# A change to a kernel

A Trainium2 kernel in Tile. Each change is traced through the code before it is run; then its result is given, and at the end why.

## The inputs

From the reference program:

~~~python
kernel_name = 'mk_gnn_resnorm_d2_gnn_r16_06e600'
~~~

The reference program's inputs, by name, type and shape:

~~~text
x: float32 [3125, 128]
src: int32 [100000]
dst: int32 [100000]
L0_gnn_W_self1: float32 [128, 128]
L0_gnn_W_neigh1: float32 [128, 128]
L0_gnn_b1: float32 [128]
L0_gnn_W_self2: float32 [128, 128]
L0_gnn_W_neigh2: float32 [128, 128]
L0_gnn_b2: float32 [128]
L1_gnn_W_pre0: float32 [256, 128]
L1_gnn_b_pre0: float32 [128]
L1_gnn_W_post0: float32 [1664, 128]
L1_gnn_b_post0: float32 [128]
L1_gnn_W_lin0: float32 [128, 128]
L1_gnn_b_lin0: float32 [128]
L1_gnn_ln_w0: float32 [128]
L1_gnn_ln_b0: float32 [128]
L1_gnn_W_pre1: float32 [256, 128]
L1_gnn_b_pre1: float32 [128]
L1_gnn_W_post1: float32 [1664, 128]
L1_gnn_b_post1: float32 [128]
L1_gnn_W_lin1: float32 [128, 128]
L1_gnn_b_lin1: float32 [128]
L1_gnn_ln_w1: float32 [128]
L1_gnn_ln_b1: float32 [128]
~~~

## The kernel

This version passes the check below. Parts that the changes do not touch are left out, as marked.

~~~python
import heapq
from contextlib import ExitStack
import numpy as np
import concourse.bass as bass
import concourse.tile as tile
from concourse import mybir
from concourse._compat import with_exitstack
F32 = mybir.dt.float32
F16 = mybir.dt.float16
BF16 = mybir.dt.bfloat16
F8 = mybir.dt.float8e4
I32 = mybir.dt.int32
I16 = mybir.dt.int16
AF = mybir.ActivationFunctionType
OP = mybir.AluOpType
AX = mybir.AxisListType
PS = bass.MemoryType.PSUM
N = 3125
E = 100000
F = 128
P = 128
NT = 25
TP = 125
LP = N - (NT - 1) * P
GN = 5
NB = 5
RUN = 256
BLK = 800
EL = 64
CAP = 40
CC = CAP + 3
KS = (40, 23, 21, 20, 19, 18, 17, 17, 16, 16, 15, 15, 14, 14, 13, 13, 12, 12, 12, 11, 11, 10, 9, 8, 7)
GC = 10
EU = 32
LOW = -60000.0
ROOT = 11.3138
MAGIC = 12582912.0
def flat(ap, offset, dims):
    return bass.AP(tensor=ap.tensor, offset=ap.offset + offset, ap=dims)
def free(ap):
    n = 1
    for s in ap.shape[1:]:
        n *= s
    return n
class Timeline:
    def __init__(self):
        self.heap, self.n, self.now, self.t, self.loaded, self.last, self.cold = [], 0, 0.0, 0.0, 0.0, None, 3.4
        self.free, self.used, self.parked, self.events = {}, {}, {}, {}
        self.log = []
    def op(self, engine, name, a, k):
        out = k["out"] if "out" in k else a[0]
        if "dma" in name:
            if "indirect" in name:
                cost, delay = 1.05, 3.0
            else:
                cost, delay = 0.46, 1.8 + out.size() * 4 / 360e3
                engine = "dge"
# ... lines 58 to 67 left out
        if engine == "pe":
            cost = 0.01 + n * 0.00042 * (4 if name == "matmul" and src[1].dtype == F32 else 1)
        elif engine == "act":
            cost = 0.06 + max(n, free(src[0])) * 0.00083 + (0.05 if "scale" in k and hasattr(k["scale"], "shape") else 0)
        elif engine == "dve":
            n = max(n, free(src[0])) if src else n
# ... lines 74 to 85 left out
    def engine(self, key, eng):
        class Engine:
            def __getattr__(_, name):
                method = getattr(eng, name)
                def call(*a, **k):
                    r = method(*a, **k)
                    self.op(key, name, a, k)
                    return r
                return call
        return Engine()
    def push(self, at, gen):
        self.n += 1
        heapq.heappush(self.heap, (at, self.n, gen))
    def add(self, gen, at=None):
        self.push(max(self.t, self.loaded) if at is None else at, gen)
    def take(self, key, most):
        if self.used.get(key, 0) >= most or self.parked.get(key):
            yield key
        else:
            self.used[key] = self.used.get(key, 0) + 1
    def give(self, *keys):
        for key in keys:
            if self.parked.get(key):
                self.push(self.t, self.parked[key].pop(0))
            else:
                self.used[key] -= 1
    def set(self, *event, at=None):
        self.events[event] = self.t if at is None else at
        for gen in self.parked.pop(event, []):
            self.push(self.events[event], gen)
    def wait(self, *event):
        if event not in self.events:
            yield event
        elif self.events[event] > self.t:
            yield self.events[event] - self.t
    def run(self, until=None):
        while self.heap and (until is None or until not in self.events):
# ... lines 123 to 131 left out
        assert until is None or until in self.events, (until, self.parked)
        assert until is not None or not any(self.parked.values()), self.parked
@with_exitstack
def tile_gnn(ctx: ExitStack, tc: tile.TileContext, I, out, dbg=None):
# ... lines 136 to 138 left out
    tl = Timeline()
    pe, act, dve, pool_, dma = (tl.engine(k, e) for k, e in (("pe", nc.tensor), ("act", nc.scalar), ("dve", nc.vector),
                                                            ("pool", nc.gpsimd), ("sp", nc.sync)))
    def pool(name, bufs=1, space=None, stack=ctx, side=None):
        kw = {} if space is None else {"space": space}
        if space in (None, PS):
            kw["reuse_waits"] = "tile"
        if side is not None:
            kw["side"] = side
        return stack.enter_context(tc.tile_pool(name=name, bufs=bufs, **kw))
    def tt(o, a, b, op):
        dve.tensor_tensor(o, a, b, op=op)
    def ts(o, a, s1, op0, s2=None, op1=None):
        if op1 is None:
            dve.tensor_scalar(o, a, s1, None, op0=op0)
        else:
            dve.tensor_scalar(o, a, s1, s2, op0=op0, op1=op1)
    def stt(o, a, s, b, op0, op1):
        dve.scalar_tensor_tensor(o, a, s, b, op0=op0, op1=op1)
    def at(ap):
        return bass.IndirectOffsetOnAxis(ap=ap, axis=0)
    def scatter(o, index, v, before):
        pool_.memset(spacer, 0.0)
        st = pool_.indirect_dma_start(out=o, out_offset=at(index), in_=v, in_offset=None)
        for b in before:
            tc.declare_no_dep(st.ins, b.ins, reason="other rows")
        before.append(st)
    def after(reader, scatters):
        for b in scatters:
            tc.add_manual_dep(reader.ins, b.ins.name,
                              mybir.DependencyInfo(mybir.DependencyClass.Sync, mybir.DependencyReason.DATA),
                              reason="rows of every scatter")
    def rows(t):
        return slice(t * TP, (t + 1) * TP)
    def row(ap):
        return ap.rearrange("(o f) -> o f", o=1)
# ... lines 175 to 179 left out
    wk = pool("wkS", 2, stack=sage2_, side="right")
    s1p = pool("s1p", stack=sage1_, side="right")
    oh = pool("oh", 3, stack=sage1_, side="right")
    A = pool("big", stack=bigx).tile([P, NT, N + 3], F8, name="A")
# ... lines 184 to 187 left out
    start = keep.tile([TP, NT], F32, name="start")
    deg = keep.tile([TP, NT], F32, name="deg")
    degc = keep.tile([TP, NT], F32, name="degc")
    rdeg = keep.tile([TP, NT], F32, name="rdeg")
    rdegx = keep.tile([TP, NT], F32, name="rdegx")
    rdegh = keep.tile([TP, NT], F32, name="rdegh")
    offk = keep.tile([TP, NT], F32, name="offk")
    stci = keep.tile([TP, NT], I32, name="stci")
    flg = const.tile([P, 8], F32, name="flg")
    ell = s2p.tile([TP, EL, NT], I16, name="ell")
    elr_ = s2p.tile([TP, EL * NT // 2], I32, name="elr")
    elr = elr_[:, :10 * EL].rearrange("p (b g k) -> p b g k", b=2, g=5)
    hp = s2p.tile([TP, 2, NT, F], F16, name="hp")
    xp = s2p.tile([TP, 2, NT, F], F16, name="xp")
    Bsb = [s2p.tile([P, 13, P], F8, name=f"Bs{i}") for i in range(3)]
    xT = s1p.tile([F, N], F32, name="xT")
    S2 = [s1p.tile([P, TP, 2, 2, 2], BF16, name="S2", bufs=3) for t in range(NB)]
    nD = [dram.tile([2, TP, GN], F32, name=f"nD{t}") for t in range(NB)]
    oD = [dram.tile([TP, F], F32, name=f"oD{t}") for t in range(NT)]
    BD = [dram.tile([P, NT * P], F8, name=f"BD{t}") for t in range(NT)]
    jp = ep.tile([P, P], I32, name="jp", bufs=1)
    th = const.tile([TP, NB], F32, name="th")
    thm = const.tile([TP, NB], F32, name="thm")
    iotaB = const.tile([P, P], BF16, name="iotaB")
    kth = const.tile([TP, GN + 1], F32, name="kth")
    cnt = const.tile([TP, CAP + 1], F32, name="cnt")
    pidx = ep.tile([P, 1], I32, name="pidx", bufs=1)
    kk = const.tile([TP, EL], F32, name="kk")
    ones = const.tile([P, P], F32, name="ones")
    ident = const.tile([P, P], F32, name="ident")
    identB = const.tile([P, P], BF16, name="identB")
    eps = const.tile([P, 1], F32, name="eps")
    spacer = const.tile([1, 1], F32, name="spacer")
    tri = const.tile([P, P], BF16, name="tri")
    onesB = const.tile([TP, TP], BF16, name="onesB")
    lowB = const.tile([TP, TP], BF16, name="lowB")
    onerow = const.tile([P, 1], F32, name="onerow")
    def iota(o, pattern, base=0, step=0):
        pool_.iota(o, pattern=pattern, base=base, channel_multiplier=step, allow_small_or_imprecise_dtypes=True)
# ... lines 227 to 253 left out
    nxt = ep.tile([TP, 1], I32, name="nxt", bufs=1)
    blk = ep.tile([TP, NB], F32, name="blk", bufs=1)
    blki = ep.tile([TP, NB], I32, name="blki", bufs=1)
    gs = ep.tile([TP, NB], F32, name="gs", bufs=1)
    gsi = ep.tile([TP, NB], I32, name="gsi", bufs=1)
    runs = {}
    def everywhere(v, o, op, k=P, name="ps1"):
        diag = ep.tile([TP, TP], F32, name="diag")
        ts(diag, ident[:TP, :TP], v, OP.mult)
        yield from tl.take("pd", 1)
        ps = psM.tile([P, TP], F32, name="pd")
        pe.matmul(ps[:k], ones[:TP, :k], diag, start=True, stop=True)
        op(o, ps[:k])
        tl.give("pd")
    def index():
        dstP = ep.tile([TP, BLK], I32, name="rowt", bufs=1)
# ... lines 270 to 272 left out
        samp = ep.tile([TP, 1], F32, name="samp", bufs=1)
        dve.tensor_copy(samp, dstP[:, 0:1])
        lt = ep.tile([TP, max(BLK, NB * TP)], BF16, name="junk", bufs=1)[:, :NB * TP].rearrange("p (b q) -> p b q", q=TP)
# ... lines 276 to 281 left out
        for t in range(NB):
            c = slice(t, t + 1)
            r = ep.tile([TP, BLK], I32, name="rowt", bufs=1)
            pool_.indirect_dma_start(out=r, out_offset=None, in_=dstrows, in_offset=at(blki[:, c]))
            yield 1.0
            junk = ep.tile([TP, max(BLK, NB * TP)], BF16, name="junk", bufs=1)[:, :BLK]
            sg = ep.tile([TP, 1], F32, name="sg")
# ... lines 289 to 296 left out
            for nm in ("dst", "src"):
                v = ep.tile([TP, RUN], I32, name="run_" + nm)
# ... lines 299 to 303 left out
        dstP = ep.tile([TP, BLK], I32, name="rowt", bufs=1)
# ... lines 305 to 307 left out
        v = ep.tile([TP, max(BLK, NB * TP)], BF16, name="junk", bufs=1)[:, :BLK]
# ... lines 309 to 312 left out
    def keys(t):
        dstR, srcR = runs.pop(t)
        e = [TP, RUN]
        dloc = ep.tile(e, F32, name="dloc")
        ts(dloc, dstR, th[:, t:t + 1], OP.subtract)
        hi = ep.tile(e, F32, name="hi", bufs=1)
        ts(hi, srcR, -62.0, OP.add, 0.008, OP.mult)
        ts(hi, hi, MAGIC, OP.add, -MAGIC, OP.add)
        lo = ep.tile(e, BF16, name="lo")
        stt(lo, hi, -125.0, srcR, OP.mult, OP.add)
        bad = ep.tile(e, F32, name="bad", bufs=1)
# ... lines 324 to 326 left out
        key = ep.tile(e, BF16, name="key")
# ... lines 328 to 331 left out
        pk = psM.tile([P, 4, P], BF16, name="pd")
# ... lines 333 to 340 left out
        sgn = ep.tile([TP, GN + 1], F32, name="sgn")
        junk = ep.tile([TP, RUN], BF16, name="junk2", bufs=1)
# ... lines 343 to 345 left out
        nd = ep.tile([TP, 2, GN], F32, name="nd")
# ... lines 347 to 353 left out
        nr = ep.tile([GN, 2, TP], F32, name="nr")
# ... lines 355 to 357 left out
        pn = psM.tile([TP, 2, GN], F32, name="pd")
# ... lines 359 to 380 left out
        w = wk.tile(d, F32, name="ew1", bufs=1)
        v = wk.tile(d, F32, name="ew2", bufs=1)
# ... lines 383 to 388 left out
    def pow2(bound, name):
        b = const.tile([P, 1], F32, name=name + "_b")
        ts(b, bound, 1e-25, OP.max, 1e25, OP.min)
        u = const.tile([P, 1], I32, name=name + "_u")
        ts(u, b.bitcast(I32), 23, OP.logical_shift_right)
        s = const.tile([P, 1], F32, name=name + "_s")
        v = const.tile([P, 1], I32, name=name + "_v")
        ts(v, u, -1.0, OP.mult, 268.0, OP.add)
        ts(s.bitcast(I32), v, 23, OP.logical_shift_left)
        r = const.tile([P, 1], F32, name=name + "_r")
# ... lines 399 to 401 left out
    def colnorm(w, name, pn):
        sq = wk.tile([P, F], F32, name="sq", bufs=3)
        act.square(sq, w)
        pe.matmul(pn, ones, sq, start=True, stop=True)
        m = const.tile([P, 1], F32, name=name + "_m")
        dve.tensor_reduce(m, pn, axis=AX.X, op=OP.max)
        act.sqrt(m, m)
        return m
    W, brow = {}, {}
    for n in ("L0_gnn_W_self1", "L0_gnn_W_neigh1", "L0_gnn_W_self2", "L0_gnn_W_neigh2"):
        W[n] = s2p.tile([F, F], F32, name=n)
    for n in ("L0_gnn_b1", "L0_gnn_b2"):
        brow[n] = s2p.tile([1, F], F32, name=n)
    sx, sh = [], []
    xv = I["x"].rearrange("(s p) f -> p s f", p=TP)
    def load_x(c):
        x = ep.tile([TP, 5, F], F32, name="x_sb")
        for a, b in ((0, 112), (112, TP)):
            dma.dma_start(x[a:b], xv[a:b, c * 5:(c + 1) * 5])
        return x
    def scales():
        xm = ep.tile([TP, 5], F32, name="xm", bufs=1)
# ... lines 424 to 428 left out
        bb = ep.tile([P, F], F32, name="bb", bufs=1)
# ... lines 430 to 436 left out
        xm1 = ep.tile([TP, 1], F32, name="xm1", bufs=1)
        dve.tensor_reduce(xm1, xm, axis=AX.X, op=OP.max)
        xmax = const.tile([P, 1], F32, name="xmax")
# ... lines 440 to 446 left out
        for k in ("L0_gnn_W_self1", "L0_gnn_W_neigh1"):
            yield from tl.take("pd", 1)
            pn = psM.tile([P, F], F32, name="pd")
# ... lines 450 to 452 left out
        hb = const.tile([P, 1], F32, name="hb")
        tt(hb, nrm[0], nrm[1], OP.add)
        ts(hb, hb, ROOT, OP.mult)
        bm = const.tile([P, 1], F32, name="bm")
# ... lines 457 to 460 left out
    def split_x(c):
# ... lines 462 to 469 left out
        for j0, m in ((0, 4), (4, 1)):
            yield from tl.take("pd", 1)
            px = psM.tile([F, 4, TP], F32, name="pd")
# ... lines 473 to 479 left out
    def build():
        for b in range(NT * NB):
# ... lines 482 to 484 left out
            o = oh.tile([P, 20, P], BF16, name="o")
# ... lines 486 to 494 left out
    def columns(b, o):
        yield from tl.take("pa", 2)
        pa = psA.tile([P, 5, P], F32, name="pa")
# ... lines 498 to 507 left out
    def sage_agg(c, tab, pg, then, name):
        tiles = list(range(c * 4, min(c * 4 + 4, NT)))
        n = len(tiles) * TP
        for s in range(NT):
            for q in range(2):
                pe.matmul(pg[:, :n], tab[:, q, s], A[:TP, s, c * 500:c * 500 + n],
                          start=s == 0 and q == 0, stop=s == NT - 1 and q == 1)
            yield
        g = wk.tile([F, 500], F32, name="aggT")
        act.copy(g[:, :n], pg[:, :n])
        tl.give("pg")
        tl.set(name, c)
        for j, t in enumerate(tiles):
            yield from then(g[:, rows(j)], t)
        tl.give("aggT")
    def sage1():
        for c in range(5):
            yield from tl.wait("xp", c)
        for c in range(7):
            yield from tl.wait("A", min(20 * (c + 1), 125) - 1)
            yield from tl.wait("deg", min(c * 4 + 3, NT - 1) // 5)
            yield from tl.take("aggT", 2)
            yield from tl.take("pg", 1)
            tl.add(sage_agg(c, xp, psM.tile([F, 500], F32, name="pg"), sage1_post, "agg1"))
            yield from tl.wait("agg1", c)
    def sage1_post(g, t):
        yield from tl.take("p1", 1)
        p1 = psM.tile([TP, F], F32, name="p1")
# ... lines 536 to 538 left out
        p2 = psM.tile([TP, F], F32, name="p2")
        pe.matmul(p2, g, W["L0_gnn_W_neigh1"], start=True, stop=True)
        yield
        o2 = wk.tile([P, F], F32, name="z", bufs=3)[:TP]
# ... lines 543 to 546 left out
        h = wk.tile([P, F], F32, name="x1", bufs=3)[:TP]
# ... lines 548 to 551 left out
    def sage1_self2(h, t):
        act.activation(hp[:, 0, t], h, AF.Copy, scale=sh[0][:TP, 0:1])
        yield from tl.take("p2", 1)
        p3 = psM.tile([F, TP], F32, name="p2")
        pe.transpose(p3, h, ident[:TP, :TP])
        yield
        hT = wk.tile([P, F], F32, name="xTt", bufs=3)[:, :TP]
# ... lines 559 to 563 left out
        p4 = psM.tile([TP, F], F32, name="p1")
# ... lines 565 to 568 left out
        o1 = wk.tile([P, F], F32, name="o1", bufs=3)[:TP]
# ... lines 570 to 574 left out
    iD = dram.tile([NT * P, CC], I32, name="iD")
    rank = keep.tile([TP, NT], I32, name="rank")
    six = keep.tile([P, NT, CC], I32, name="six")
    kmax = keep.tile([P, NT], F32, name="kmax")
# ... lines 579 to 594 left out
    def order():
# ... lines 596 to 623 left out
        rc = keep.tile([TP, NT], F32, name="rc")
        dve.tensor_reduce(rc, other.rearrange("p k t -> p t k"), axis=AX.X, op=OP.add)
        yield
        sv0 = keep.tile([TP, 1, NT], I16, name="sv0")
# ... lines 628 to 649 left out
        for o, m in ((tot, onesB), (pre, lowB)):
            for t0 in range(0, NT, 12):
                n = min(12, NT - t0)
                yield from tl.take("pd", 1)
                pr = psd["pd"].tile([TP, 12 * (CAP + 1)], F32, name="pd")
# ... lines 655 to 658 left out
        run = keep.tile([TP, 2, CAP + 1], F32, name="run")
# ... lines 660 to 673 left out
        zi = keep.tile([NT * P - N, CC], I32, name="zi")
# ... lines 675 to 685 left out
    sent = {"i": [], "x": [], "o": []}
    def make_B():
        k = 0
        for t in range(NT):
            yield from tl.wait("A", t * 5 + 4)
            for s0, s1 in ((0, 13), (13, NT)):
                yield from tl.take("B", 1)
                a = wk.tile([P, 13, TP], F8, name="As")
# ... lines 694 to 697 left out
                for s in range(s0, s1, 4):
                    n = min(4, s1 - s)
                    yield from tl.take("pd", 1)
                    pd = psd["pd"].tile([P, 4, TP], F32, name="pd")
# ... lines 702 to 716 left out
    def first():
        for b in range(NB):
            yield from tl.wait("ell", b)
        for t in range(NT):
            yield from tl.wait("hp", t)
        yield from tl.wait("sorted")
        yield from tl.take("B", 1)
        tl.set("first")
# ... lines 725 to 730 left out
    fast = ExitStack()
    wtp = pool("wtp", stack=fast)
    T = wtp.tile([P, 2, NT, 3 * F], F16, name="T")
    WX = [wtp.tile([F, 3 * F], F32, name=f"WX{l}") for l in range(2)]
    WF = wtp.tile([F, 4, 3, F], F32, name="WF")
    bX = [wtp.tile([1, 2 * F], F32, name=f"bX{l}") for l in range(2)]
    lnw = [wtp.tile([P, F], F32, name=f"lnw{l}") for l in range(2)]
    lnb = [wtp.tile([P, F], F32, name=f"lnb{l}") for l in range(2)]
    wpx = ExitStack()
    wpp = pool("wpp", 1, stack=wpx)
    psc = ExitStack()
    psC = pool("psC", 1, PS, stack=psc)
# ... lines 743 to 745 left out
    xD = [dram.tile([N, F], F32, name=f"xD{l}") for l in range(2)]
    gD = [dram.tile([N, 7 * F], F32, name="gD0"), dram.tile([N, 4 * F], F32, name="gD1")]
    wD = [[dram.tile([F, 3 * F], F32, name=f"wxD{l}"), dram.tile([F, 12 * F], F32, name=f"wfD{l}"),
           dram.tile([1, 2 * F], F32, name=f"bxD{l}")] for l in range(2)]
    has = keep.tile([TP, NT], F32, name="has")
    avg = const.tile([P, 1], F32, name="avg")
    ravg = const.tile([P, 1], F32, name="ravg")
    nrm, sT = [], [None, None]
    def lowest():
        low = wpp.tile([1, 2, 2 * F], F16, name="low")
        pool_.memset(low[:, 0], LOW)
        pool_.memset(low[:, 1], 0.0)
        for q in range(2):
            dma.dma_start(T[TP:TP + 1, q, :, F:], low[:, q:q + 1].to_broadcast([1, NT, 2 * F]))
        yield
    def logs():
        ts(has, deg, 0.0, OP.is_gt)
        lg = keep.tile([TP, NT], F32, name="lg")
        lgs = keep.tile([TP, 2], F32, name="lgs")
# ... lines 765 to 767 left out
        psL = psC.tile([P, 2], F32, name="pd")
# ... lines 769 to 776 left out
    def weights():
        for l in range(2):
# ... lines 779 to 782 left out
            wl = wpp.tile([F, F], F32, name="wl")
            dma.dma_start(wl, I[f"L1_gnn_W_lin{l}"])
            bpo = wpp.tile([F, 1], F32, name="bpo")
            dma.dma_start(bpo, I[f"L1_gnn_b_post{l}"].rearrange("(f o) -> f o", o=1))
            bl = wpp.tile([1, F], F32, name="bl")
# ... lines 788 to 792 left out
            pw = psC.tile([F, 4, F], F32, name="pw")
            nrm.append(colnorm(wx[:, 2 * F:], f"n3{l}", pw[:, 0]))
            tl.give("pw")
            tb = const.tile([P, 1], F32, name=f"tb{l}")
            if l == 0:
                ts(tb, nrm[0], ROOT, OP.mult)
            else:
                junk = wk.tile([P, F], F32, name="sq", bufs=3)
                tb2 = const.tile([P, 1], F32, name="tb2")
# ... lines 802 to 809 left out
            for b0 in range(0, 13, 4):
                n = min(4, 13 - b0)
                wp = wpp.tile([F, 4, F], F32, name="wp")
# ... lines 813 to 815 left out
                pw = psC.tile([F, 4, F], F32, name="pw")
# ... lines 817 to 819 left out
                wt = wpp.tile([F, 4, F], F32, name="wt")
# ... lines 821 to 824 left out
                pw = psC.tile([F, 4, F], F32, name="pw")
# ... lines 826 to 828 left out
                for j in range(n):
                    b = b0 + j
                    o = wx[:, F:2 * F] if b == 0 else wf[:, (0, 2, 3, 1)[(b - 1) % 4], (b - 1) // 4]
                    act.copy(o, pw[:, j])
                tl.give("pw")
                yield
                if b0 == 0:
                    yield from tl.take("pw", 1)
                    pw = psC.tile([F, 4, F], F32, name="pw")
# ... lines 838 to 847 left out
    def sage2():
        for c in range(7):
            yield from tl.take("aggT", 2)
            yield from tl.take("pg", 2)
            tl.add(sage_agg(c, hp, psC.tile([F, 500], F32, name="pg", bufs=2), sage2_post, "agg2"))
            yield from tl.wait("agg2", c)
    def layernorm(z, o, w, b, wk, n=P):
        st = wk.tile([P, 6], F32, name="bn", bufs=4)[:n]
        dve.bn_stats(st, z)
        mv = wk.tile([P, 2], F32, name="mv", bufs=4)[:n]
        dve.bn_aggr(mv, st)
        yield
        sd = wk.tile([P, 1], F32, name="sd", bufs=4)[:n]
        act.activation(sd, mv[:, 1:2], AF.Sqrt, bias=eps[:n, 0:1])
        yield
        dve.reciprocal(sd, sd)
        if w is None:
            ts(o, z, mv[:, 0:1], OP.subtract, sd[:, 0:1], OP.mult)
        else:
            stt(o, z, mv[:, 0:1], w, OP.subtract, OP.mult)
            stt(o, o, sd[:, 0:1], b, OP.mult, OP.add)
    def sage2_post(g, t):
        yield from tl.take("z", 3)
        o1 = wk.tile([P, F], F32, name="o1", bufs=3)[:TP]
        dma.dma_start(o1, oD[t])
        yield
        yield from tl.take("p2", 1)
        p2 = psC.tile([TP, F], F32, name="p2")
        pe.matmul(p2, g, W["L0_gnn_W_neigh2"], start=True, stop=True)
        z = wk.tile([P, F], F32, name="z", bufs=3)[:TP]
        stt(z, p2, rdegh[:, t:t + 1], o1, OP.mult, OP.add)
        tl.give("p2")
        tl.add(table0(z, t))
    def table0(z, t):
        x1 = wk.tile([P, F], F32, name="x1", bufs=3)[:TP]
        yield from layernorm(z, x1, None, None, wk, TP)
        if "x1" in dbg:
            dma.dma_start(dbg["x1"][rows(t)], x1)
        dma.dma_start(gD[0][rows(t), 6 * F:], x1)
        yield
        yield from tl.wait("WX", 0)
        yield from tl.take("pT", 1)
        pT = psC.tile([F, TP], F32, name="pT")
        pe.transpose(pT, x1, ident[:TP, :TP])
        yield
        xTt = wk.tile([P, F], F32, name="xTt", bufs=3)[:, :TP]
        act.copy(xTt, pT)
        tl.give("pT")
        yield
        yield from tl.take("pc", 1)
        pc = psC.tile([TP, 3 * F], F32, name="pc")
        pe.matmul(pc, xTt, WX[0], start=True, stop=False)
# ... lines 900 to 902 left out
        xs = wk.tile([P, F], F32, name="xs", bufs=3)[:TP]
        act.activation(xs, xj, AF.Copy, scale=sT[0][0][:TP, 0:1])
        dma.dma_start(xD[0][rows(t)], xs)
        cp = wk.tile([P, 2 * F], F32, name="cp", bufs=3)[:TP]
# ... lines 907 to 913 left out
    def fill(xs, s0, n, wk, bufs):
        t = slice(s0, s0 + n)
        sq = wk.tile([P, n, F], F32, name="sq", bufs=bufs)[:TP]
# ... lines 917 to 927 left out
    def second():
        for t in range(NT):
            yield from tl.wait("T", t)
        yield from tl.wait("weights")
        yield from tl.wait("six")
        yield from tl.wait("BD", NT - 1)
        tl.set("second")
    for g in (lowest(), logs(), weights(), sage2(), second()):
        tl.add(g, tl.now)
    tl.run(("second",))
# ... lines 938 to 940 left out
    gp = pool("gp", 3, stack=fast)
    bp = pool("bp", 2, stack=fast)
    wk = pool("wk", 2, stack=fast)
    psB = pool("psB", 2, PS, stack=fast)
    psS = pool("psS", 1, PS, stack=fast)
    psQ = pool("psQ", 1, PS, stack=fast)
    rD = [dram.tile([P, 2 * F], F32, name=f"rD{i}") for i in range(NT)]
    sD = [dram.tile([P, 3 * F], F32, name=f"sD{i}") for i in range(NT)]
    fint = keep.tile([P, 1], I32, name="fint")
    hasS = keep.tile([P, NT], F32, name="hasS")
    ampS = keep.tile([P, NT], F32, name="ampS")
    attS = keep.tile([P, NT], F32, name="attS")
    def scalars():
        kov = keep.tile([P, NT], F32, name="kov")
        tt(kov, six[:, :, CAP], kmax, OP.is_gt)
        dve.tensor_reduce(flg[:, 4:5], kov, axis=AX.X, op=OP.max)
        fsum = keep.tile([P, 1], F32, name="fsum")
        dve.tensor_reduce(fsum, flg, axis=AX.X, op=OP.add)
        yield from tl.take("pt", 1)
        psF = psQ.tile([P, 1], F32, name="pt")
        pe.matmul(psF, ones, fsum, start=True, stop=True)
        ts(fint, psF, 1.0, OP.min)
        tl.give("pt")
        yield
        dve.tensor_copy(attS, six[:, :, CAP + 2])
        ts(hasS, attS, 0.0, OP.is_gt)
        ts(attS, attS, 1.0, OP.max)
# ... lines 968 to 975 left out
    def layer(l):
        si = sT[l][1]
        f1 = keep.tile([TP, NT], F32, name=f"f1_{l}")
        f2 = keep.tile([TP, NT], F32, name=f"f2_{l}")
        f3 = keep.tile([P, NT], F32, name=f"f3_{l}")
        f3n = keep.tile([P, NT], F32, name=f"f3n_{l}")
        def factors():
            ts(f1, rdeg, si[:TP, 0:1], OP.mult)
            ts(f2, f1, si[:TP, 0:1], OP.mult, 65536.0, OP.mult)
            yield from tl.wait("scalars")
            ts(f3, hasS, si[:, 0:1], OP.mult)
            ts(f3n, f3, -1.0, OP.mult)
            tl.set(l, "factors")
        def rows_B():
            for t in range(NT):
                yield from tl.wait("BD", t)
                yield from tl.take("Bt", 2)
                b = bp.tile([P, NT * P], F8, name="Bt")
                dma.dma_start(b, BD[t])
                st["B", t] = b
                tl.set(l, "Bt", t)
                yield 0
        def tiles():
            for s in range(NT):
                yield from tl.wait(l, "T", s)
            for t in range(NT):
# ... lines 1002 to 1004 left out
                m = wk.tile([P, 4, F], F32, name="m")
                acc = [bp.tile([P, 4, 2 * F], F32, name=f"acc{k}", bufs=1) for k in range(2)]
                for s0 in range(0, NT, 4):
                    n = min(4, NT - s0)
                    yield from tl.take("pb", 2)
                    pb = psB.tile([P, 4, 2 * F], F32, name="pb")
# ... lines 1011 to 1018 left out
                    if s0 == 0:
                        yield from tl.take("ps", 1)
                        ps = psS.tile([P, 2 * F], F32, name="ps")
# ... lines 1022 to 1028 left out
            tl.set(l, "tiles")
        def most(s0, n, pb, accs, m):
            acc = accs[s0 // 4 % 2]
            if s0 < 8:
# ... lines 1033 to 1042 left out
        def moments(t, ps, m):
            e2 = wk.tile([P, 2, F], F32, name="e2")[:TP]
# ... lines 1045 to 1056 left out
        def gathers():
            for i in range(NT):
                k0 = 0
                parts = -(-KS[i] // GC)
                for c in range(parts):
                    n = -(-(KS[i] - k0) // (parts - c))
                    yield from tl.take("g", 3)
                    g = gp.tile([P, GC, F], F32, name="g")
                    for k in range(n):
                        q = pool_.indirect_dma_start(out=g[:, k, :], out_offset=None, in_=xD[l],
                                                     in_offset=at(six[:, i, k0 + k:k0 + k + 1]))
                        if l and i == k0 == k == 0:
                            after(q, sent["x"])
                    k0 += n
                    tl.add(reduce(i, c, parts, g, n))
                    yield -3.0
        def reduce(i, c, parts, g, n):
            if c == 0:
                st["r", i] = wk.tile([P, 2, F], F32, name="r")
            r = st["r", i]
            o = r if c == 0 else wk.tile([P, 2, F], F32, name="r2", bufs=1)
            v = g[:, :n].rearrange("p k f -> p f k")
# ... lines 1079 to 1083 left out
            if c == parts - 1:
                dma.dma_start(rD[i], st.pop(("r", i)).rearrange("p a f -> p (a f)"))
                tl.add(tail(i), tl.stored)
            yield
        def loads():
            for t in range(NT):
                yield from tl.wait(l, "g", t)
            w = 7 * F if l == 0 else 4 * F
            for i in range(NT):
                yield from tl.take("v", 5)
                if i % 5 < 3:
                    v = wk.tile([P, 7 * F], F32, name="v", bufs=3)
                else:
                    v = bp.tile([P, 4, 2 * F], F32, name=f"acc{i % 5 - 3}", bufs=1).rearrange("p a f -> p (a f)")[:, :7 * F]
                pool_.indirect_dma_start(out=v[:, :w], out_offset=None, in_=gD[l],
                                         in_offset=at(six[:, i, CAP + 1:CAP + 2]))
                if l:
                    dma.dma_start(v[:, w:], sD[i])
                st["v", i] = v
                tl.set(l, "v", i, at=tl.loaded)
                yield -3.0
        def tail(i):
            yield from tl.wait(l, "v", i)
            yield from tl.wait(l, "factors")
            yield from tl.take("tail", 4)
            v = st.pop(("v", i))
            u = wk.tile([P, 2, F], F32, name="u", bufs=4)
            dma.dma_start(u.rearrange("p a f -> p (a f)"), rD[i])
# ... lines 1112 to 1117 left out
            tt(v[:, :F], v[:, :F], c, OP.add)
            if l == 0 and "st" in dbg:
                dma.dma_start(dbg["st"][i][:, :2 * F], v[:, :2 * F])
                dma.dma_start(dbg["st"][i][:, 2 * F:], u_)
                dma.dma_start(dbg["six"][i], six[:, i])
            yield
            yield from tl.take("pt", 1)
            pt = psQ.tile([F, 4, P], F32, name="pt")
            for j, a in enumerate((v[:, :F], v[:, F:2 * F], u[:, 0], u[:, 1])):
                pe.transpose(pt[:, j], a, ident)
            yield
            yield from tl.take("mt", 2)
            mt = wk.tile([F, 4, P], F32, name="mt")
            act.copy(mt, pt)
            tl.give("pt")
            yield
            yield from tl.wait("WF", l)
            yield from tl.take("pq", 2)
            pq = psQ.tile([P, 3, F], F32, name="pq", bufs=2)
            for j in range(4):
                pe.matmul(pq.rearrange("p a f -> p (a f)"), mt[:, j], WF[:, j].rearrange("k a f -> k (a f)"),
                          start=j == 0, stop=j == 3)
                yield
            tl.give("mt")
            y = wk.tile([P, F], F32, name="y", bufs=4)
            stt(y, pq[:, 1], ampS[:, i:i + 1], base, OP.mult, OP.add)
            stt(y, pq[:, 2], attS[:, i:i + 1], y, OP.mult, OP.add)
            tt(y, pq[:, 0], y, OP.add)
            tl.give("pq")
            if i == NT - 1:
                tl.set(l, "projected")
            h = wk.tile([P, F], F32, name="h", bufs=4)
            yield from layernorm(y, h, lnw[l], lnb[l], wk)
            n = P if i < NT - 1 else LP
            if l:
                tt(y, h, res, OP.add)
                yield
                z = wk.tile([P, F], F32, name="z", bufs=4)
                yield from layernorm(y, z, None, None, wk)
                scatter(out, six[:n, i, CAP + 1:CAP + 2], z[:n], sent["o"])
                tl.give("tail", "v")
                return
            stt(h, h, 0.0, res, OP.max, OP.add)
# ... lines 1161 to 1163 left out
            yield from tl.take("pt", 1)
            pT = psQ.tile([F, P], F32, name="pt")
            pe.transpose(pT, h, ident)
            yield
            hT = wk.tile([F, P], F32, name="hT", bufs=4)
            act.copy(hT, pT)
            tl.give("pt")
            tt(res, res, h, OP.add)
            yield
            yield from tl.take("pq", 2)
            pc = psQ.tile([P, 3 * F], F32, name="pq", bufs=2)
            pe.matmul(pc, hT, WX[1], start=True, stop=False)
            pe.matmul(pc[:, :2 * F], ones[:1, :], bX[1], start=False, stop=True)
            yield
            act.activation(y, pc[:, 2 * F:], AF.Copy, scale=sT[1][0][:, 0:1])
            scatter(xD[1], six[:n, i, CAP + 1:CAP + 2], y[:n], sent["x"])
            tl.set("x", i, at=tl.stored)
            act.activation(c, pc[:, :F], AF.Copy, scale=hasS[:, i:i + 1])
            act.copy(base, pc[:, F:2 * F])
            tl.give("pq")
            dma.dma_start(sD[i], v[:, 4 * F:])
            tl.give("tail", "v")
        st = {}
        for g in (factors(), rows_B(), tiles(), gathers(), loads()):
            tl.add(g)
    def next_table():
# ... lines 1190 to 1195 left out
        yield from tl.wait(0, "tiles")
        tl.add(second_layer())
        for c in range(5):
            yield from tl.take("g", 3)
            g = gp.tile([P, GC, F], F32, name="g")
            xs = g[:TP, :5]
            q = dma.dma_start(xs, xv1[:, c * 5:(c + 1) * 5])
            if c == 0:
                after(q, sent["x"])
            yield
            sq = g[:TP, 5:10]
# ... lines 1207 to 1219 left out
    def second_layer():
        layer(1)
        yield
# ... lines 1223 to 1235 left out
        general(tc, I, out, dict(ones=ones, ident=ident, eps=eps, wD=wD))
def general(tc, I, out, C):
    nc = tc.nc
    def tt(o, a, b, op):
        nc.vector.tensor_tensor(o, a, b, op=op)
    def ts(o, a, s1, op0, s2=None, op1=None):
        if op1 is None:
            nc.vector.tensor_scalar(o, a, s1, None, op0=op0)
        else:
            nc.vector.tensor_scalar(o, a, s1, s2, op0=op0, op1=op1)
    def stt(o, a, s, b, op0, op1):
        nc.vector.scalar_tensor_tensor(o, a, s, b, op0=op0, op1=op1)
    ones, ident = C["ones"], C["ident"]
    with ExitStack() as ctx:
        gb = ctx.enter_context(tc.tile_pool(name="gb", bufs=1))
        gw = ctx.enter_context(tc.tile_pool(name="gw", bufs=2))
        gd = ctx.enter_context(tc.tile_pool(name="gd", bufs=1, space=bass.MemoryType.DRAM))
        gq = ctx.enter_context(tc.tile_pool(name="gq", bufs=1, space=bass.MemoryType.PSUM))
        tab = gb.tile([F, N, 4], F32, name="tab")
        acc = gb.tile([F, N, 4], F32, name="acc")
        xT = [gb.tile([F, N], F32, name=f"gxT{i}") for i in range(2)]
        W = {}
        for n in ("W_self1", "W_neigh1", "W_self2", "W_neigh2"):
            W[n] = gb.tile([F, F], F32, name="g" + n)
            nc.sync.dma_start(W[n], I["L0_gnn_" + n])
        for n in ("b1", "b2"):
            W[n] = gb.tile([1, F], F32, name="g" + n)
            nc.sync.dma_start(W[n], I["L0_gnn_" + n].rearrange("(o f) -> o f", o=1))
        hD = [gd.tile([N, F], F32, name=f"ghD{i}") for i in range(2)]
        dD = gd.tile([1, N], F32, name="gdD")
        WX, WF, bX, lnw, lnb = [], [], [], [], []
        for l in range(2):
            for lst, d, shape in ((WX, C["wD"][l][0], [F, 3 * F]), (WF, C["wD"][l][1], [F, 4, 3, F]),
                                  (bX, C["wD"][l][2], [1, 2 * F])):
                lst.append(gb.tile(shape, F32, name=f"gw{len(shape)}{shape[0]}{l}"))
                v = lst[-1]
                nc.sync.dma_start(v.rearrange("k a b f -> k (a b f)") if len(shape) == 4 else v, d)
            for lst, n in ((lnw, "w"), (lnb, "b")):
                lst.append(gb.tile([TP, F], F32, name=f"gln{n}{l}"))
                nc.sync.dma_start(lst[-1], flat(I[f"L1_gnn_ln_{n}{l}"], 0, [[0, TP], [1, F]]))
        rows = lambda t: slice(t * TP, (t + 1) * TP)
        def edges():
            nc.vector.memset(acc[:, :, :2], 0.0)
            nc.vector.memset(acc[:, :, 2:], -3.0e38)
            with tc.For_i(0, E, EU) as e0:
                ed = gw.tile([1, 2, EU], I32, name="ed")
                for j, n in enumerate(("src", "dst")):
                    nc.sync.dma_start(ed[:, j], I[n].rearrange("(o e) -> o e", o=1)[:, bass.ds(e0, EU)])
                for k in range(EU):
                    a, d = (nc.vector.value_load(ed[0:1, j, k:k + 1], min_val=0, max_val=N - 1) for j in range(2))
                    for op, c in ((OP.add, slice(0, 2)), (OP.max, slice(2, 4))):
                        tt(acc[:, bass.ds(d, 1), c], acc[:, bass.ds(d, 1), c], tab[:, bass.ds(a, 1), c], op)
        def transposed(xt, o, t):
            p = gq.tile([F, TP], F32, name="gp1")
            nc.tensor.transpose(p, xt, ident[:TP, :TP])
            nc.scalar.copy(o[:, rows(t)], p)
        def fill(second):
            if second:
                nc.scalar.square(tab[:, :, 1], tab[:, :, 0])
            else:
                nc.vector.memset(tab[:, :, 1:2], 1.0)
            nc.vector.tensor_copy(tab[:, :, 2], tab[:, :, 0])
            ts(tab[:, :, 3], tab[:, :, 0], -1.0, OP.mult)
        for t in range(NT):
            xt = gw.tile([TP, F], F32, name="gx")
# ... lines 1301 to 1306 left out
        dr = gb.tile([NT, TP], F32, name="gdr")
        nc.sync.dma_start(dr, dD.rearrange("o (t p) -> (o t) p", p=TP))
        pd = gq.tile([TP, NT], F32, name="gp1")
        nc.tensor.transpose(pd, dr, ident[:NT, :NT])
        small = lambda n: gb.tile([TP, NT], F32, name="g" + n)
# ... lines 1312 to 1316 left out
        lgs = gb.tile([TP, 1], F32, name="glgs")
        nc.scalar.activation(lg, deg, AF.Ln, bias=1.0, accum_out=lgs)
        pl = gq.tile([P, 1], F32, name="gp1")
        nc.tensor.matmul(pl, ones[:TP, :], lgs, start=True, stop=True)
        avg = gb.tile([P, 1], F32, name="gavg")
        nc.scalar.mul(avg, pl, 1.0 / N)
        ravg = gb.tile([P, 1], F32, name="gravg")
# ... lines 1324 to 1328 left out
        def project(wf, ms, w0, base, y, t):
            pt = gq.tile([F, 2, TP], F32, name="gp2")
            for j in range(2):
                nc.tensor.transpose(pt[:, j], ms[:, j], ident[:TP, :TP])
            mt = gw.tile([F, 2, TP], F32, name="gmt")
            nc.scalar.copy(mt, pt)
            pq = gq.tile([TP, 3, F], F32, name="gp3")
# ... lines 1336 to 1341 left out
        def layernorm(z, o):
            st = gw.tile([TP, 6], F32, name="gbn")
            nc.vector.bn_stats(st, z)
            mv = gw.tile([TP, 2], F32, name="gmv")
            nc.vector.bn_aggr(mv, st)
            sd = gw.tile([TP, 1], F32, name="gsd")
            nc.scalar.activation(sd, mv[:, 1:2], AF.Sqrt, bias=C["eps"][:TP, 0:1])
            nc.vector.reciprocal(sd, sd)
            ts(o, z, mv[:, 0:1], OP.subtract, sd[:, 0:1], OP.mult)
        def sage(t, xin, wself, wneigh, b):
            p1 = gq.tile([TP, F], F32, name="gp1")
            nc.tensor.matmul(p1, xin[:, rows(t)], W[wself], start=True, stop=False)
            nc.tensor.matmul(p1, ones[:1, :TP], W[b], start=False, stop=True)
            p2 = gq.tile([TP, F], F32, name="gp2")
            nc.tensor.matmul(p2, acc[:, rows(t), 0], W[wneigh], start=True, stop=True)
            o = gw.tile([TP, F], F32, name="go")
            nc.scalar.activation(o, p2, AF.Copy, scale=rdeg[:, t:t + 1])
            tt(o, p1, o, OP.add)
            return o
# ... lines 1361 to 1367 left out
        for t in range(NT):
            h = sage(t, xT[1], "W_self2", "W_neigh2", "b2")
            xt = gw.tile([TP, F], F32, name="gx")
            nc.sync.dma_start(xt, I["x"][rows(t)])
            tt(h, h, xt, OP.add)
            x1 = gw.tile([TP, F], F32, name="gx1")
# ... lines 1374 to 1376 left out
        for l in range(2):
            xin = xT[l]
            for t in range(NT):
                pj = gq.tile([F, TP], F32, name="gp1")
# ... lines 1381 to 1384 left out
            for t in range(NT):
                p4 = gq.tile([TP, 4, F], F32, name="gp4")
                for j in range(4):
                    nc.tensor.transpose(p4[:, j], acc[:, rows(t), j], ident)
                pc = gq.tile([TP, 2 * F], F32, name="gp2")
                nc.tensor.matmul(pc, xin[:, rows(t)], WX[l][:, :2 * F], start=True, stop=False)
                nc.tensor.matmul(pc, ones[:1, :TP], bX[l], start=False, stop=True)
                ch = gw.tile([TP, 2, F], F32, name="gch")
                nc.scalar.activation(ch[:, 0], pc[:, :F], AF.Copy, scale=has[:, t:t + 1])
                nc.scalar.copy(ch[:, 1], pc[:, F:])
                ms = gw.tile([TP, 2, F], F32, name="gms")
                e2 = gw.tile([TP, 2, F], F32, name="ge2")
# ... lines 1397 to 1403 left out
                y = gw.tile([TP, F], F32, name="gy")
                project(WF[l], ms, 0, ch[:, 1], y, t)
                mm = gw.tile([TP, 2, F], F32, name="gmm")
# ... lines 1407 to 1410 left out
                h = gw.tile([TP, F], F32, name="gh")
# ... lines 1412 to 1414 left out
                prev = gw.tile([TP, F], F32, name="gprev")
# ... lines 1416 to 1420 left out
                else:
                    tt(h, h, prev, OP.add)
                    x1 = gw.tile([TP, F], F32, name="gx1")
                    nc.sync.dma_start(x1, hD[0][rows(t)])
                    tt(h, h, x1, OP.add)
                    z = gw.tile([TP, F], F32, name="gz")
                    layernorm(h, z)
                    nc.sync.dma_start(out[rows(t)], z)
def kernel(**inputs):
# ... lines 1430 to 1433 left out
    for name, a in inputs.items():
        a = np.ascontiguousarray(a)
        arrays[f"in_{name}"] = a
        aps[name] = nc.dram_tensor(f"in_{name}", a.shape, mybir.dt.from_np(a.dtype), kind="ExternalInput").ap()
    out = nc.dram_tensor("out_0", (N, F), F32, kind="ExternalOutput").ap()
# ... lines 1439 to 1443 left out
~~~

## The check

Each version is built for the chip and then run in the instruction-level simulator with its race detector on. The run must end, and the outputs must be finite and agree with the reference within bounds. A version can fail by a data race, a semaphore race, a deadlock, NaN or inf, wrong values, a read of memory that it has not written, or a refusal by the build. The simulator fills memory that was never written with NaN and refuses most reads of bytes that still belong to an earlier tile. Tile gives a tile its slot at its first write; tiles of one tag take their slots in the order in which the code first writes them, while other ready work may be reordered; a deadlock over slots is found when the kernel is built.

## Change 1, to the kernel above

~~~diff
--- before.py
+++ after.py
@@ -31,6 +31,8 @@
 CC = CAP + 3
 KS = (40, 23, 21, 20, 19, 18, 17, 17, 16, 16, 15, 15, 14, 14, 13, 13, 12, 12, 12, 11, 11, 10, 9, 8, 7)
 GC = 10
+NV = 10
+NTAIL = 7
 EU = 32
 LOW = -60000.0
 ROOT = 11.3138
@@ -751,10 +753,10 @@
     avg = const.tile([P, 1], F32, name="avg")
     ravg = const.tile([P, 1], F32, name="ravg")
     nrm, sT = [], [None, None]
+    low = wtp.tile([1, 2, 2 * F], F16, name="low")
+    pool_.memset(low[:, 0], LOW)
+    pool_.memset(low[:, 1], 0.0)
     def lowest():
-        low = wpp.tile([1, 2, 2 * F], F16, name="low")
-        pool_.memset(low[:, 0], LOW)
-        pool_.memset(low[:, 1], 0.0)
         for q in range(2):
             dma.dma_start(T[TP:TP + 1, q, :, F:], low[:, q:q + 1].to_broadcast([1, NT, 2 * F]))
         yield
@@ -956,11 +958,11 @@
         dve.tensor_reduce(flg[:, 4:5], kov, axis=AX.X, op=OP.max)
         fsum = keep.tile([P, 1], F32, name="fsum")
         dve.tensor_reduce(fsum, flg, axis=AX.X, op=OP.add)
-        yield from tl.take("pt", 1)
-        psF = psQ.tile([P, 1], F32, name="pt")
+        yield from tl.take("pq", 3)
+        psF = psQ.tile([P, 3, F], F32, name="pq", bufs=3)[:, 0, :1]
         pe.matmul(psF, ones, fsum, start=True, stop=True)
         ts(fint, psF, 1.0, OP.min)
-        tl.give("pt")
+        tl.give("pq")
         yield
         dve.tensor_copy(attS, six[:, :, CAP + 2])
         ts(hasS, attS, 0.0, OP.is_gt)
@@ -1088,13 +1090,11 @@
         def loads():
             for t in range(NT):
                 yield from tl.wait(l, "g", t)
+            Tv = T.bitcast(F32).rearrange("p q t f -> p (q t f)")[:, :NV * 7 * F].rearrange("p (n f) -> p n f", n=NV)
             w = 7 * F if l == 0 else 4 * F
             for i in range(NT):
-                yield from tl.take("v", 5)
-                if i % 5 < 3:
-                    v = wk.tile([P, 7 * F], F32, name="v", bufs=3)
-                else:
-                    v = bp.tile([P, 4, 2 * F], F32, name=f"acc{i % 5 - 3}", bufs=1).rearrange("p a f -> p (a f)")[:, :7 * F]
+                yield from tl.take("v", NV)
+                v = Tv[:, i % NV]
                 pool_.indirect_dma_start(out=v[:, :w], out_offset=None, in_=gD[l],
                                          in_offset=at(six[:, i, CAP + 1:CAP + 2]))
                 if l:
@@ -1105,9 +1105,9 @@
         def tail(i):
             yield from tl.wait(l, "v", i)
             yield from tl.wait(l, "factors")
-            yield from tl.take("tail", 4)
+            yield from tl.take("tail", NTAIL)
             v = st.pop(("v", i))
-            u = wk.tile([P, 2, F], F32, name="u", bufs=4)
+            u = wk.tile([P, 2, F], F32, name="u", bufs=NTAIL)
             dma.dma_start(u.rearrange("p a f -> p (a f)"), rD[i])
             yield
             c, base, res = (v[:, k * F:(k + 1) * F] for k in (4, 5, 6))
@@ -1121,57 +1121,56 @@
                 dma.dma_start(dbg["st"][i][:, 2 * F:], u_)
                 dma.dma_start(dbg["six"][i], six[:, i])
             yield
-            yield from tl.take("pt", 1)
-            pt = psQ.tile([F, 4, P], F32, name="pt")
+            yield from tl.take("pb", 2)
+            pt = psB.tile([P, 4, 2 * F], F32, name="pb")[:, :2].rearrange("p a (b f) -> p (a b) f", b=2)
             for j, a in enumerate((v[:, :F], v[:, F:2 * F], u[:, 0], u[:, 1])):
                 pe.transpose(pt[:, j], a, ident)
             yield
             yield from tl.take("mt", 2)
             mt = wk.tile([F, 4, P], F32, name="mt")
             act.copy(mt, pt)
-            tl.give("pt")
+            tl.give("pb")
             yield
             yield from tl.wait("WF", l)
-            yield from tl.take("pq", 2)
-            pq = psQ.tile([P, 3, F], F32, name="pq", bufs=2)
+            yield from tl.take("pq", 3)
+            pq = psQ.tile([P, 3, F], F32, name="pq", bufs=3)
             for j in range(4):
                 pe.matmul(pq.rearrange("p a f -> p (a f)"), mt[:, j], WF[:, j].rearrange("k a f -> k (a f)"),
                           start=j == 0, stop=j == 3)
                 yield
             tl.give("mt")
-            y = wk.tile([P, F], F32, name="y", bufs=4)
+            y = wk.tile([P, F], F32, name="y", bufs=NTAIL)
             stt(y, pq[:, 1], ampS[:, i:i + 1], base, OP.mult, OP.add)
             stt(y, pq[:, 2], attS[:, i:i + 1], y, OP.mult, OP.add)
             tt(y, pq[:, 0], y, OP.add)
             tl.give("pq")
             if i == NT - 1:
                 tl.set(l, "projected")
-            h = wk.tile([P, F], F32, name="h", bufs=4)
+            h = wk.tile([P, F], F32, name="h", bufs=NTAIL)
             yield from layernorm(y, h, lnw[l], lnb[l], wk)
             n = P if i < NT - 1 else LP
             if l:
                 tt(y, h, res, OP.add)
                 yield
-                z = wk.tile([P, F], F32, name="z", bufs=4)
-                yield from layernorm(y, z, None, None, wk)
-                scatter(out, six[:n, i, CAP + 1:CAP + 2], z[:n], sent["o"])
+                yield from layernorm(y, h, None, None, wk)
+                scatter(out, six[:n, i, CAP + 1:CAP + 2], h[:n], sent["o"])
                 tl.give("tail", "v")
                 return
             stt(h, h, 0.0, res, OP.max, OP.add)
             if "h1" in dbg:
                 dma.dma_start(dbg["h1"][i], h)
             yield
-            yield from tl.take("pt", 1)
-            pT = psQ.tile([F, P], F32, name="pt")
+            yield from tl.take("pb", 2)
+            pT = psB.tile([P, 4, 2 * F], F32, name="pb")[:, 0, :P]
             pe.transpose(pT, h, ident)
             yield
-            hT = wk.tile([F, P], F32, name="hT", bufs=4)
+            hT = wk.tile([F, P], F32, name="hT", bufs=3)
             act.copy(hT, pT)
-            tl.give("pt")
+            tl.give("pb")
             tt(res, res, h, OP.add)
             yield
-            yield from tl.take("pq", 2)
-            pc = psQ.tile([P, 3 * F], F32, name="pq", bufs=2)
+            yield from tl.take("pq", 3)
+            pc = psQ.tile([P, 3 * F], F32, name="pq", bufs=3)
             pe.matmul(pc, hT, WX[1], start=True, stop=False)
             pe.matmul(pc[:, :2 * F], ones[:1, :], bX[1], start=False, stop=True)
             yield
@@ -1195,6 +1194,7 @@
             yield from tl.wait("x", i)
         yield from tl.wait(0, "tiles")
         tl.add(second_layer())
+        tl.add(lowest())
         for c in range(5):
             yield from tl.take("g", 3)
             g = gp.tile([P, GC, F], F32, name="g")
~~~

### Trace

**Step 1. The diff by hunk.**
- Constants `NV = 10` and `NTAIL = 7`.
- `low` moves from `wpp` to `wtp`. Its two memsets run once, outside `lowest()`.
- `scalars`: tag `pt` becomes `pq` in `psQ`, three bufs, view `[:, 0, :1]`.
- `loads`: the `v` tiles (wk x3, acc0, acc1) become ten slices of `T` viewed as F32.
- `tail`: seven in flight; `u`, `y`, `h` get 7 bufs.
- `tail`: both transposes go to `psB` tag `pb`; `pq` gets 3 bufs.
- `tail`: `z` gives way to `h`, and `hT` drops to 3 bufs.
- `next_table`: `tl.add(lowest())` after `tl.add(second_layer())`.

**Step 2. Size and legality of the T view.** `T` is `[P, 2, NT, 3 * F]` F16, 2·25·384·2 = 38400 bytes per partition, 9600 F32 words. `NV*7*F` = 8960, which fits. Slot 9 covers words 8064 to 8959. Slots start at multiples of 3584 bytes, so 4-byte alignment holds. The innermost 384 halves become 192 words, and `(q t f)` is contiguous. All operands start at partition 0, so VectorE inputs share a quadrant.

**Step 3. PSUM banks.** `pb` is 4·256·4 = 4096 bytes, two banks, two bufs: 4. `ps` is 1024 bytes: 1. `pq` is 1536 bytes, one bank: formerly 2 bufs plus `pt` at one bank, now 3 bufs. Both sums give 8. An unseen `psQ` user of `pt` would make 9; every printed one in this phase was changed, and the left-out lines cannot be judged.

**Step 4. Shapes in the banks.** `[:, :2]` gives `[P, 2, 256]`; the rearrange with b=2 gives `[P, 4, 128]`, 2048 bytes, wholly in the first bank. Four transposes, none accumulating, go to disjoint columns, as the Trainium skill's PSUM page allows. `[:, 0, :P]` is `[128, 128]` and F equals P. The `pq` matmul writes 384 columns, within 512. `psF` is `[P, 1]`, read by VectorE, one PSUM input.

**Step 5. SBUF.** `wk` loses 3·3584 + 4·512 + 512 = 13312 bytes and gains 3·1024 + 3·512 + 3·512 = 6144. `low` adds 1024 to `wtp`, but `wpp` loses the same. The late phase shrinks.

**Step 6. Can a `v` load overwrite `T` while layer l's tiles still need it?** Tracing order fixes the meaning: a matmul traced after the load would see row data. `loads` first waits `tl.wait(l, "g", t)` for t = 0..24. The place where that event is set is left out. The printed lines show `most(s0, n, pb, accs, m)` and `moments(t, ps, m)` sharing `m` of 4F. The gather reads `w = 4 * F` or 7F from `gD[l]`, whose store carries that aggregate, so the event has to follow the last `most` of tile 24 for the passing code to read complete rows. That `most` consumes the last `pb`; `moments`, which writes the rest of the aggregate, consumes `ps` and is traced after the last `T` matmul. The write-after-read is then traced and Tile supplies the wait. This rests partly on unseen lines.

**Step 7. Slot reuse by `i % NV`.** `take("v", NV)` counts only. Load 10 goes to slot 0 after any one `give`. If tail 1 finished before tail 0, load 10 would be traced before tail 0's remaining reads, and tail 0 would use row 10's data. Can tails overtake? They start in order: reduces are in order of i, and `tl.set(l, "v", i, at=tl.loaded)` rises. `take` parks a newcomer when anyone is parked, `pop(0)` is FIFO, and equal heap times fall back on `self.n`. Each stage uses the same ops with equal sizes, so completions keep order. First trip: tail 0 gives, load 10 takes slot 0. Middle: tail 5 gives, load 15 takes slot 5. Last: load 24 takes slot 4 after tail 14. The left-out part of `run` decides what a bare `yield` waits for, so this remains a residual risk.

**Step 8. Layer 0 to layer 1.** After `tl.set("x", i, ...)`, layer 0 tails still write `c`, `base` and read `v` for `sD[i]`, but no `yield` stands between `scatter` and the final `give`. `next_table` waits on `x` before its fills, so these accesses are traced before the new `T` writes. The `v` count returns to zero: 25 takes, 25 gives.

**Step 9. Row 125 of T.** The `v` gathers write all 128 partitions, destroying the LOW row. Does anything restore it? `tl.add(lowest())` writes `T[TP:TP + 1, q, :, F:]` again; `low` now lives in `wtp`, which outlasts `wpp`, so its bytes are valid. Is it traced before layer 1's tiles? `add` pushes at `max(self.t, self.loaded)` as of that moment. `tiles` of layer 1 waits for all 25 `T` events, which need five later `xs` loads and fills. So `lowest` is traced first, and tracking orders its DMA against the matmuls. Columns `:F` of that row were not written by `lowest()` before either, so no printed reader loses data.

**Step 10. In-place `h`.** `tt(y, h, res, OP.add)` reads `h` before the second layernorm; that one takes statistics of `y` and writes `h`. The scatter reads `h[:n]`; last tail n = 53. Seven bufs match seven tails.

**Step 11. Deadlock over slots.** Seven tails share `bn`, `mv`, `sd` with 4 bufs and `hT` with 3. A fifth `mv` write would wait for the first tail's release, whose readers do not depend on the fifth tail; other ready work may go ahead. For `hT`: a fourth copy waits for `pc` of the first, which waits for `pq`. FIFO parking puts that `pc` before any later `pq`, so holders ahead of it got their `pb` earlier and no cycle forms. A `pb` holder waiting for `mt` is served because `mt` holders need only `pq`, and `pq` holders need no further `pb`.

**Step 12. `pb` shared with tiles.** Tails wait on `v`, hence on all `g`, so the tiles of that layer have passed. Layer 1's tiles start only after layer 0's `x` events, by when its tails hold nothing.

**Step 13. Weighing.** No fault found on the printed lines. The riskiest new access is the gather into `Tv[:, i % NV]`. It is closed by the `g` waits, the FIFO `pop(0)` and the re-run of `lowest()`. The main remaining failure would be wrong values from a tail overtaking or an early `g` event; next is a build refusal over an unseen `pt` user. The forecast is a pass.

Verdict before the run: it passes the check (chance of passing: 75 in 100).

### Result

The version deadlocked.

~~~text
DeadlockException: Deadlock detected!
Tile mv_17155 (needed by I-17156, InstBNStatsAggregate from kernel.py::93) is waiting for a slot of tag 'mv' (without tag= or offset=, a tile's tag is its name) of pool 'wk' (bufs=4); all of that tag's slots are held by mv_17121, mv_17130, mv_17140, mv_17151.
If the tiles on a line above must be live at the same time, raise bufs= for their tag or give some of them another tag.
  line 1439, in kernel: with tile.TileContext(nc) as tc:
~~~

## Trying a fix

The build stops at `mv_17155`, needed by I-17156, an `InstBNStatsAggregate`, so `dve.bn_aggr(mv, st)`. Tag `mv` of pool `wk` has bufs=4, held by mv_17121, mv_17130, mv_17140 and mv_17151. In `layernorm` two yields separate that write from the last read of `mv`, so other tails run in between. `take("tail", 4)` once capped open statistics at four; `take("tail", NTAIL)` admits seven and set the fault off, while `u`, `y` and `h` alone got NTAIL slots. Step 11 trusted the holders' readers to go ahead; the message does not show what holds them back. A repair must supply one slot per tail for `bn`, `mv` and `sd`. `hT` with 3 slots has the same shortfall. Lowering NTAIL would undo the change; a parameter leaves `table0` at four.

~~~diff
--- before.py
+++ after.py
@@ -854,11 +854,11 @@
             tl.add(sage_agg(c, hp, psC.tile([F, 500], F32, name="pg", bufs=2), sage2_post, "agg2"))
             yield from tl.wait("agg2", c)
-    def layernorm(z, o, w, b, wk, n=P):
-        st = wk.tile([P, 6], F32, name="bn", bufs=4)[:n]
+    def layernorm(z, o, w, b, wk, n=P, bufs=4):
+        st = wk.tile([P, 6], F32, name="bn", bufs=bufs)[:n]
         dve.bn_stats(st, z)
-        mv = wk.tile([P, 2], F32, name="mv", bufs=4)[:n]
+        mv = wk.tile([P, 2], F32, name="mv", bufs=bufs)[:n]
         dve.bn_aggr(mv, st)
         yield
-        sd = wk.tile([P, 1], F32, name="sd", bufs=4)[:n]
+        sd = wk.tile([P, 1], F32, name="sd", bufs=bufs)[:n]
         act.activation(sd, mv[:, 1:2], AF.Sqrt, bias=eps[:n, 0:1])
         yield
@@ -1148,10 +1148,10 @@
                 tl.set(l, "projected")
             h = wk.tile([P, F], F32, name="h", bufs=NTAIL)
-            yield from layernorm(y, h, lnw[l], lnb[l], wk)
+            yield from layernorm(y, h, lnw[l], lnb[l], wk, bufs=NTAIL)
             n = P if i < NT - 1 else LP
             if l:
                 tt(y, h, res, OP.add)
                 yield
-                yield from layernorm(y, h, None, None, wk)
+                yield from layernorm(y, h, None, None, wk, bufs=NTAIL)
                 scatter(out, six[:n, i, CAP + 1:CAP + 2], h[:n], sent["o"])
                 tl.give("tail", "v")
@@ -1165,5 +1165,5 @@
             pe.transpose(pT, h, ident)
             yield
-            hT = wk.tile([F, P], F32, name="hT", bufs=3)
+            hT = wk.tile([F, P], F32, name="hT", bufs=NTAIL)
             act.copy(hT, pT)
             tl.give("pb")
~~~

A tail traces the last read of one `mv` before it writes its next, so seven tails keep at most seven open and the next write reuses a slot whose readers are already traced. The small tags add 288 bytes with padding and `hT` 2048, less than the 7168 that the change freed in `wk`. What remains is a slip the deadlock hid: a tail overtaking in the `T` slots. Passing is more likely than not. Chance of passing: 77 in 100.

The patched version passed the check.

The run confirms that seven slots for each statistics tag, together with seven for `hT`, end the deadlock; the patched version was not run on a chip. It shows that these counts are enough, not that a repair must supply them all: no run tried five or six slots. `bn` is not held across a yield, since `bn_aggr` reads it directly after `bn_stats` writes it, so the count of open tails does not by itself ask for more `bn` slots. The patch cures the fault for the check and keeps all seven tails. No run tested the `bn`, `sd` or `hT` hunks alone, so "the same shortfall" for `hT` holds as a count, not as a proven fault; its hunk sets aside the change's cut to 3.

## Why change 1 failed

The deciding rule comes from the message: a tag's `bufs` limits its tiles that are live at once. `take("tail", 4)` protected these lines before, because a tail runs one `layernorm` at a time and each tag had four slots. Likely the closing read is ordered behind the blocked aggregate on the Vector engine; neither the message nor the run names that link.

On a chip. The build stops while the instructions are being ordered, so no program exists and nothing reaches a chip.

The trace in hindsight. Step 11 reached the place and closed it wrongly: "A fifth `mv` write would wait for the first tail's release, whose readers do not depend on the fifth tail; other ready work may go ahead." Data independence was taken as enough. That the first tail's reads would go ahead of the blocked `bn_aggr` was treated as a guarantee.

The diff never touched `layernorm`, and step 10's "Seven bufs match seven tails" applied the comparison to `h` alone.

The `hT` argument in step 11 was also no count: FIFO order on `pq` does not bound how many `hT` copies are traced before the first `pc`. The patched version gives `hT` seven slots, so its run neither bears the argument out nor refutes it. Step 13 then left deadlock out of its remaining risks.

To carry over. When a change raises how many generators may be in flight, compare the new limit with `bufs` of every tag they hold across a yield, including tags in helper functions that the diff does not touch. Independence of the data is not enough to rule out a deadlock over slots when the freeing read is traced later than the blocked write.
